# A change to a kernel

A Trainium2 kernel in raw Bass. Each change is traced through the code before it is run; then its result is given, and at the end why.

## The inputs

The reference program's inputs, by name, type and shape:

~~~text
x: float32 [4, 512, 256]
ctx_768: float32 [4, 1601, 192]
L0_attn_w_r: float32 [256, 256]
L0_attn_w_k: float32 [256, 256]
L0_attn_w_v: float32 [256, 256]
L0_attn_w_g: float32 [256, 256]
L0_attn_w_o: float32 [256, 256]
L0_attn_time_maa_k: float32 [256]
L0_attn_time_maa_v: float32 [256]
L0_attn_time_maa_r: float32 [256]
L0_attn_time_maa_g: float32 [256]
L0_attn_time_decay: float32 [16]
L0_attn_time_faaaa: float32 [16]
L0_attn_ln_g: float32 [256]
L0_attn_ln_b: float32 [256]
L0_xattn_W_d2v: float32 [256, 192]
L0_xattn_b_d2v: float32 [256]
L0_xattn_W_img: float32 [256, 256]
L0_xattn_b_img: float32 [256]
L0_xattn_W_txt: float32 [256, 256]
L0_xattn_b_txt: float32 [256]
L0_xattn_W_att0: float32 [128, 256]
L0_xattn_b_att0: float32 [128]
L0_xattn_W_att1: float32 [128, 256]
L0_xattn_b_att1: float32 [128]
L0_xattn_W_f1: float32 [1024, 512]
L0_xattn_b_f1: float32 [1024]
L0_xattn_W_f2: float32 [256, 1024]
L0_xattn_b_f2: float32 [256]
L0_ffn_Wg: float32 [256, 8]
L0_ffn_gamma: float32 [8, 256]
L0_ffn_beta: float32 [8, 256]
L0_ffn_W1: float32 [8, 256, 1024]
L0_ffn_b1: float32 [8, 1024]
L0_ffn_W2: float32 [8, 1024, 256]
L0_ffn_b2: float32 [8, 256]
L1_attn_W_qkv: float32 [768, 256]
L1_attn_b_qkv: float32 [768]
L1_attn_W_proj: float32 [256, 256]
L1_attn_b_proj: float32 [256]
L1_attn_gamma: float32 [256]
L1_attn_beta: float32 [256]
L1_xattn_Wq: float32 [256, 256]
L1_xattn_bq: float32 [256]
L1_xattn_Wk: float32 [192, 256]
L1_xattn_bk: float32 [256]
L1_xattn_Wv: float32 [192, 256]
L1_xattn_bv: float32 [256]
L1_xattn_Wo: float32 [256, 256]
L1_xattn_bo: float32 [256]
L1_ffn_wqkv: float32 [2, 256, 1536]
L1_ffn_q_scale: float32 [2, 64]
L1_ffn_k_scale: float32 [2, 64]
L1_ffn_wo: float32 [2, 512, 256]
L1_ffn_ln_g: float32 [2, 256]
L1_ffn_ln_b: float32 [2, 256]
L1_ffn_w1: float32 [2, 256, 1364]
L1_ffn_b1: float32 [2, 1364]
L1_ffn_w2: float32 [2, 682, 256]
L1_ffn_b2: float32 [2, 256]
~~~

## The kernel

This version passes the check below. Parts that the changes do not touch are left out, as marked.

~~~python
from collections import namedtuple
from contextlib import ExitStack
import numpy as np
import concourse.bass as bass
from concourse import mybir
F32 = mybir.dt.float32
BF16 = mybir.dt.bfloat16
ALU = mybir.AluOpType
ACT = mybir.ActivationFunctionType
AX = mybir.AxisListType
P = 128
B, T, D = 4, 512, 256
NTOK = B * T
TILES = NTOK // P
TPB = T // P
HALVES = D // P
# ... lines 17 to 19 left out
KT = -(-S2 // P)
KLAST = S2 - (KT - 1) * P
ROUND = 12582912.0
NE, FF = 8, 1024
H0, N0 = 16, 16
HX, NX = 8, 32
HL, NL = 8, 64
# ... lines 27 to 104 left out
        self.done = m.emptied[bank], m.uses[bank]
# ... lines 106 to 109 left out
class Machine:
# ... lines 111 to 116 left out
    def signals(self, names, first=0):
        names = names.split()
        while len(self.lines) < first + len(names):
            sem = self.ctx.enter_context(self.nc.semaphore("signal%d" % len(self.lines)))
            self.lines.append([sem, 0])
        return namedtuple("Signals", names)(*[Signal(line) for line in self.lines[first:first + len(names)]])
    def banks(self, steps, banks, signalled=True):
# ... lines 124 to 133 left out
def mingle(main, side):
    steps, done = [], 0
    for n, step in enumerate(main):
        want = len(side) * (n + 1) // len(main)
        steps += [step] + side[done:want]
        done = want
    return steps
def flat(steps):
    return [label for step in steps for label in step]
def ordinals(plan):
    seen, at = {}, {}
    for step in plan:
        seen[step[0]] = at[step] = seen.get(step[0], 0) + 1
    return at
def norm_dve(m, s, nth, src, dst, tiles, eps_col=0):
# ... lines 149 to 155 left out
    v.wait_ge(*s.deviation(nth))
    v.reciprocal(m.rstd[:, a:b], m.std[:, a:b]).then_inc(*s.v_step.up())
    v.wait_ge(*s.v_step.now())
    for i in tiles:
        v.tensor_scalar(dst[:, i, :], src[:, i, :], m.mv[:, i, 0:1], m.rstd[:, i:i + 1],
                        ALU.subtract, ALU.mult).then_inc(*s.normed.up())
def norm_act(m, s, nth, tiles, eps_col=0):
    act = m.nc.scalar
    a, b = tiles[0], tiles[-1] + 1
    act.wait_ge(*s.variance(len(tiles) * nth))
# ... lines 166 to 174 left out
def rwkv_plan():
# ... lines 176 to 181 left out
        steps = []
# ... lines 183 to 188 left out
    def finish(b):
# ... lines 190 to 193 left out
    plan = flat(first[0:3]) + [("tables",)] + flat(first[3:])
    for b in range(B):
        side = finish(b - 1) if b else []
# ... lines 197 to 199 left out
def rwkv(m):
    nc = m.nc
    with ExitStack() as ctx:
        sb = lambda name, shape, dt=F32: ctx.enter_context(nc.sbuf_tensor(name, list(shape), dt))
        ring = lambda name, n, shape: [sb("%s%d" % (name, i), shape) for i in range(n)]
        t = {"w_" + n: sb("w_" + n, [P, HALVES, D]) for n in "rkvgo"}
        t.update(rate_row=sb("rate_row", [P, H0]), rate_col=sb("rate_col", [P, 2]),
                 nrate_row=sb("nrate_row", [P, H0]), nrate_col=sb("nrate_col", [P, 2]),
                 wmat=sb("decay_mask", [P, H0, P]), wkey=sb("key_decay", [P, H0]),
                 wquery=sb("query_decay", [P, 2, P]), wstate=sb("state_decay", [P, 2]))
# ... lines 210 to 215 left out
        t.update(sq=sb("sq_ch", [P, HALVES, T]), std=sb("g_std", [P, TPB * H0]), wide=sb("g_wide", [P, TPB * D]), head4=sb("head_of_half", [P, 4]))
        plan = rwkv_plan()
# ... lines 218 to 223 left out
        kinds = {k for k, _ in general}
        steps = []
        for step in plan:
# ... lines 227 to 234 left out
        use.update(m.banks([p for p in plan if p[0] == "open"], (4,), signalled=False))
# ... lines 236 to 240 left out
        last = [use["channels", B - 1, 0].done, use["channels", B - 1, 1].done, s.headed.now()]
        settle(m, last)
def settle(m, last):
    nc = m.nc
    for e in (nc.tensor, nc.vector, nc.scalar, nc.gpsimd, nc.sync):
        for wait in last:
# ... lines 247 to 260 left out
def rwkv_pe(m, s, t, plan, at, use):
# ... lines 262 to 265 left out
    for step in plan:
        kind = step[0]
        if kind in ("receptance", "key", "gate"):
# ... lines 269 to 278 left out
        elif kind in ("key_tok", "value"):
# ... lines 280 to 292 left out
        elif kind == "open":
# ... lines 294 to 296 left out
            state = t["state"][(TPB * b + c) % 2]
# ... lines 298 to 317 left out
        elif kind == "score":
            b, c, h = step[1:]
            nth = at["heads", b, c, h]
            if (c, h) == (0, 0):
                pe.wait_ge(*use["key", b, 1].done)
            pe.wait_ge(*s.headed(nth))
# ... lines 324 to 380 left out
        elif kind == "channels":
            b, = step[1:]
            pe.wait_ge(*s.normed(TPB * b + TPB))
            for h in range(HALVES):
                turn_pe(m, use["channels", b, h], m.x_tok, b, h)
def rwkv_dve(m, s, t, plan, at, use):
# ... lines 387 to 392 left out
    for step in plan:
        kind = step[0]
# ... lines 395 to 400 left out
        elif kind == "mix":
# ... lines 402 to 405 left out
            if n > 2:
                old, c = users[(n - 3) % 4]
                v.wait_ge(*use[old, (n - 3) // 4, c].full)
# ... lines 409 to 438 left out
        elif kind == "open":
            b, c = step[1:]
            if c < TPB - 1:
                u = use["outer", b, c]
                outer = t["outer"][c % 2]
                old, new = t["state"][(TPB * b + c) % 2], t["state"][(TPB * b + c + 1) % 2]
# ... lines 445 to 479 left out
        elif kind == "gated":
            b, h = step[1:]
            y = t["y_ch"][b % 2][:, h, :]
            v.wait_ge(*use["spread", b, h].done)
# ... lines 484 to 492 left out
        elif kind == "norm":
            b, = step[1:]
            v.wait_ge(*use["project", b, 1].done)
# ... lines 496 to 501 left out
def rwkv_act(m, s, t, plan, at, use):
# ... lines 503 to 505 left out
    for step in plan:
        kind = step[0]
        if kind == "tables":
# ... lines 509 to 517 left out
            act.activation(t["wkey"][:], t["nrate_row"][:], ACT.Exp, scale=m.const("left")).then_inc(*s.decays.up())
        elif kind in ("receptance", "key", "gate"):
# ... lines 520 to 547 left out
        elif kind == "product":
            b, c, q = step[1:]
            u = use["open", b, c]
            if q == 3:
                if b > 1 and c == 0:
                    act.wait_ge(*use["project", b - 2, 1].full)
# ... lines 554 to 562 left out
        elif kind == "variance":
            b, = step[1:]
            act.wait_ge(*use[step].full)
            act.activation(t["std"][:], use[step].ap[:, 0:TPB * H0], ACT.Sqrt, scale=1.0 / N0, bias=m.eps[:, 2:3]).then_inc(*use[step].free)
        elif kind == "invert":
            b, = step[1:]
            if b:
                for h in range(HALVES):
                    act.wait_ge(*use["spread", b - 1, h].full)
# ... lines 572 to 583 left out
def rwkv_pool(m, s, t, plan, at, use):
# ... lines 585 to 587 left out
    for step in plan:
        kind = step[0]
# ... lines 590 to 607 left out
        elif kind == "open":
            b, c = step[1:]
            if c == 0:
# ... lines 611 to 613 left out
                g.memset(t["state"][(TPB * b) % 2][:], 0.0).then_inc(*s.zeroed.up())
# ... lines 615 to 622 left out
    plan = [("score", layer, 0, 0), ("score", layer, 0, 1), ("exp", layer, 0)]
# ... lines 624 to 634 left out
def bitnet(m):
    nc = m.nc
    with ExitStack() as outer:
        sb = lambda name, shape, dt=F32, ctx=outer: ctx.enter_context(nc.sbuf_tensor(name, list(shape), dt))
# ... lines 639 to 646 left out
        steps = [("peak", 3), ("spread", 3), ("sum", 0)] + [("text", g, o) for g in range(4) for o in range(HALVES)]
# ... lines 648 to 664 left out
                steps += [("channels", tile // 4 - 1, h) for h in range(HALVES)]
# ... lines 666 to 715 left out
def peak_pe(m, s, t, use, nth, slot):
    pe = m.nc.tensor
    u = use["peak", slot]
    pe.wait_ge(*s.peak(nth))
# ... lines 720 to 742 left out
def ternary_dve(m, s, t, use, weights, nth, tmp):
# ... lines 744 to 751 left out
    for name, p, c, w in weights:
        j = slice(WID[name], WID[name] + 1)
        ins = v.tensor_scalar(t["wscale"][:, j], u.ap[:, j], 1.0 / (p * c * w), 1e-5, ALU.mult, ALU.max)
        ins.then_inc(*(u.free if name == weights[-1][0] else s.v_step.up()))
# ... lines 756 to 880 left out
def bitnet_weights_sp(m, s, t, use):
    sp, dram = m.nc.sync, m.dram
    sp.wait_ge(*use["values", 1, B - 1, 12].full)
    for name, p, c, w in LARGE:
        sp.dma_start(t["raw_" + name][0:p], dram["bn_" + name].rearrange("(c p) o -> p c o", p=p)).then_inc(*s.f_loaded.up(16))
def bitnet_attention_pe(m, s, t, use, layer, plan):
# ... lines 887 to 908 left out
    pe.wait_ge(*use["values", layer, B - 1, 12].done)
    for step in plan:
        kind = step[0]
# ... lines 912 to 964 left out
            v.scalar_tensor_tensor(t["values"][0:rows, b, g:g + cnt, :], u.ap[0:rows, 0:cnt * P].rearrange("p (a d) -> p a d", d=P),
                                   sc[0:rows], brow[0:rows].unsqueeze(1).to_broadcast([rows, cnt, P]),
                                   ALU.mult, ALU.add).then_inc(*u.free)
# ... lines 968 to 972 left out
    for step in plan:
        kind = step[0]
# ... lines 975 to 1027 left out
    for step in plan:
        kind = step[0]
# ... lines 1030 to 1049 left out
def bitnet_ffn_pe(m, s, t, use):
    pe = m.nc.tensor
    done = 8 + 96
# ... lines 1053 to 1070 left out
    for tile in range(TILES):
# ... lines 1072 to 1078 left out
        if tile % 4 == 3 and tile > 4:
            g = tile // 4 - 1
            pe.wait_ge(*s.normed(TPB * g + TPB))
            for h in range(HALVES):
                turn_pe(m, use["channels", g, h], m.x_tok, g, h)
    pe.wait_ge(*s.normed(TILES))
# ... lines 1085 to 1137 left out
def bitnet_ffn_act(m, s, t, use):
# ... lines 1139 to 1144 left out
    for b in range(B):
        for ft in range(8):
            u = use["hidden", b, ft]
            act.wait_ge(*u.full)
            act.activation(t["hid"][:, ft, b * T:(b + 1) * T], u.ap, ACT.Relu, scale=t["s_out"][:, 5:6],
# ... lines 1150 to 1159 left out
def bitnet_channels_act(m, use, g):
    u = use["channels", g, 0]
    m.nc.scalar.wait_ge(*u.full)
    m.nc.scalar.copy(m.x_ch[:, 0, g * BANK:(g + 1) * BANK], u.ap).then_inc(*u.free)
PAIRS = 2
SLOT = 2 * P
SLOTS = PAIRS * NTOK // SLOT + NE - 1
# ... lines 1167 to 1170 left out
def slots_plan():
    plan = [("turn", 0)]
    for j in range(SLOTS):
        for q in range(4):
            plan.append(("first", j, q))
            if q == 1 and j + 1 < SLOTS:
                plan.append(("turn", j + 1))
        if j < B:
            plan += [("gates", j)] + [("residual", tile) for tile in group(j)]
        if j:
            plan.append(("second", j - 1))
# ... lines 1182 to 1186 left out
def experts(m):
    nc = m.nc
    with ExitStack() as ctx:
        sb = lambda name, shape, dt=F32: ctx.enter_context(nc.sbuf_tensor(name, list(shape), dt))
        t = dict(w1=sb("moe_w1", [P, NE, 2, HALVES, FF], BF16), w2=sb("moe_w2", [P, NE, 2, 8, D], BF16),
# ... lines 1192 to 1196 left out
                 count=sb("tile_count", [P, NE]), base=sb("tile_base", [P, NE]), owner=sb("tile_owner", [P, SLOTS]),
# ... lines 1198 to 1202 left out
        t.update(raw=[raw[:, 0:1024], raw[:, 1024:2048], m.x_ch[:, 1, 0:1024], m.x_ch[:, 1, 1024:2048]],
                 hat=rows, value=[quarter(raw[:], n) for n in range(2)], act=[quarter(raw[:], 2 + n) for n in range(2)],
                 x_in=[quarter(flat_rows, n) for n in range(3)], y_out=[quarter(flat_rows, 3 + n) for n in range(2)],
                 gates=flat_rows[0:NE, 5 * BANK:6 * BANK],
                 x=[flat_rows[:, (6 + n) * BANK:(7 + n) * BANK].bitcast(BF16).rearrange("p (x h c) -> p x h c", x=2, h=HALVES)
                    for n in range(2)],
# ... lines 1209 to 1211 left out
        s = m.signals("g_loaded raw0_loaded raw1_loaded raw2_loaded raw3_loaded padded v_step top_shifted top_exp gated counted "
                      "variance deviation normed split_high low_pool low_dve addressed owned x0_loaded x1_loaded x2_loaded "
                      "in_high in_low h_high h_low stored0 stored1 combined")
        moved = m.signals("scattered back0 back1 back2 back3 back4 back5 back6 back7", first=70)
        plan = slots_plan()
        steps = [("gate",), ("place",)] + [p for p in plan]
        steps += [("channels", g, h) for g in range(B) for h in range(HALVES)]
# ... lines 1219 to 1224 left out
        settle(m, [use["channels", B - 1, h].done for h in range(HALVES)])
# ... lines 1226 to 1268 left out
    for step in plan:
        kind, j = step[:2]
# ... lines 1271 to 1275 left out
def experts_pe(m, s, t, use, plan):
# ... lines 1277 to 1287 left out
    before, every = t["seen"][0][:, EARLY - 1:EARLY + TILES - 1, :], t["seen"][0][:, EARLY + TILES - 1, :]
# ... lines 1289 to 1298 left out
    for step in plan:
        kind, j = step[:2]
# ... lines 1301 to 1348 left out
    for g in range(B):
        pe.wait_ge(*s.normed(TILES + TPB * g + TPB))
        for h in range(HALVES):
            turn_pe(m, use["channels", g, h], m.x_tok, g, h)
def experts_dve(m, s, moved, t, use, plan):
# ... lines 1354 to 1389 left out
    count, base, place = t["count"], t["base"], t["place"]
    tiny = m.x_ch[:, 0, 0:NE * NE].rearrange("p (a b) -> p a b", b=NE)
    v.wait_ge(*u.full)
    v.tensor_scalar(count[:], u.ap[:, TILES * NE:(TILES + 1) * NE], 1.0 / SLOT, 0.498, ALU.mult, ALU.add).then_inc(*s.v_step.up())
    v.wait_ge(*s.v_step.now())
    v.tensor_scalar(count[:], count[:], ROUND, ROUND, ALU.add, ALU.subtract).then_inc(*s.v_step.up())
    v.wait_ge(*s.v_step.now())
    v.tensor_tensor(tiny, m.const("lower").rearrange("p (a b) -> p a b", b=NE), count[:].unsqueeze(1).to_broadcast([P, NE, NE]),
# ... lines 1398 to 1403 left out
    v.tensor_tensor(count[:], count[:], base[:], ALU.add).then_inc(*s.v_step.up())
    v.wait_ge(*u.done)
    pairs = [P, PAIRS, TILES, NE]
    spread = m.x_ch[:, 0, 1024:1024 + PAIRS * TILES * NE].rearrange("p (k t e) -> p k t e", k=PAIRS, e=NE)
    v.tensor_tensor(spread, chosen[:], place[:].unsqueeze(1).to_broadcast(pairs), ALU.mult).then_inc(*s.v_step.up())
    v.wait_ge(*s.v_step.now())
    v.tensor_reduce(t["slot"][:], spread, AX.X, ALU.add).then_inc(*s.v_step.up())
# ... lines 1411 to 1415 left out
    v.tensor_tensor(tall, m.const("ramp")[:, 0:SLOTS].unsqueeze(2).to_broadcast(grid), count[:].unsqueeze(1).to_broadcast(grid),
# ... lines 1417 to 1451 left out
    v.tensor_tensor(spread, chosen[:], gate[:].unsqueeze(1).to_broadcast(pairs), ALU.mult).then_inc(*s.v_step.up())
    v.wait_ge(*s.v_step.now())
    v.tensor_reduce(t["weight"][:], spread, AX.X, ALU.add).then_inc(*s.v_step.up())
    v.tensor_scalar(gsum[:], gsum[:], 1.0, None, ALU.add).then_inc(*s.v_step.up())
    v.wait_ge(*s.v_step.now())
    for step in plan:
        kind, j = step[:2]
# ... lines 1459 to 1491 left out
def experts_act(m, s, t, use, plan):
    act = m.nc.scalar
    def split(p):
        src, high, low = piece(t, p)
        act.wait_ge(*raw_loaded(s, p)(16 * (p // RAWS + 1)))
        act.copy(high, src).then_inc(*s.split_high.up())
    split(0)
    split(1)
    act.wait_ge(*s.top_shifted(1))
    act.activation(t["sc"][:], t["sc"][:], ACT.Exp).then_inc(*s.top_exp.up())
    for p in range(2, 6):
        split(p)
    act.wait_ge(*s.variance(TILES))
    act.activation(m.std[:], m.mv[:, :, 1], ACT.Sqrt, bias=m.eps[:, 1:2]).then_inc(*s.deviation.up())
    for p in range(6, PIECES):
        split(p)
    for step in plan:
        kind, j = step[:2]
        u = use[step]
        if kind == "turn":
# ... lines 1512 to 1514 left out
            for h in range(HALVES):
                ins = act.activation(t["value"][j % 2][:, h, :], u.ap[:, h * SLOT:(h + 1) * SLOT], ACT.Identity,
                                     scale=t["gamma"][:, j, h:h + 1], bias=t["beta"][:, j, h:h + 1])
# ... lines 1518 to 1541 left out
def experts_pool(m, s, moved, t):
# ... lines 1543 to 1548 left out
    g.wait_ge(*s.normed(TILES))
# ... lines 1550 to 1553 left out
            g.indirect_dma_start(m.dram["slots_in"], to, t["hat"][:, tile, :], None).then_inc(*moved.scattered.up(16))
    for j in range(SLOTS):
        x = t["x"][j % 2]
        g.wait_ge(*s.in_high(j + 1))
        g.tensor_tensor(x[:, 1], t["value"][j % 2], x[:, 0], ALU.subtract).then_inc(*s.in_low.up())
        for q in range(4):
            n, hidden, f = 4 * j + q, t["hidden"][j % 2], slice(2 * q, 2 * q + 2)
            g.wait_ge(*s.h_high(n + 1))
            g.tensor_tensor(hidden[:, 1, f, :], t["act"][n % 2], hidden[:, 0, f, :], ALU.subtract).then_inc(*s.h_low.up())
    for j in range(SLOTS - 2, SLOTS):
        g.wait_ge(*stored(s, j)(16 * (j // 2 + 1)))
    for tile in range(TILES):
        for k in range(PAIRS):
            where = bass.IndirectOffsetOnAxis(ap=t["slot_i"][:, k, tile:tile + 1], axis=0)
# ... lines 1568 to 1606 stand in the diff
def value_steps(b):
    return [("value", b, kt) for kt in range(0, KT, 2)]
def linear_attention(m, kept):
    nc = m.nc
    with ExitStack() as ctx:
        sb = lambda name, shape, dt=F32: ctx.enter_context(nc.sbuf_tensor(name, list(shape), dt))
        ring = lambda name, n, shape: [sb("%s%d" % (name, i), shape) for i in range(n)]
        t = dict(wqkv=sb("la_wqkv", [P, HALVES, 3 * D]), wproj=sb("la_wproj", [P, HALVES, D]), q=ring("la_q", 2, [P, HALVES, T]),
                 low=ring("la_min", 2, [P, BANK]), kv=ring("la_kv", 2, [P, 2 * D]), k_phi=ring("la_k", 2, [P, TPB, D]),
                 v_tok=ring("la_v", 2, [P, TPB, HALVES, P + 1]), kvd=ring("la_kvd", 2, [P, HALVES, CV]), den=ring("la_den", 2, [P, H0]),
                 o_tok=ring("la_o", 2, [P, TPB, D]), o_ch=sb("la_oc", [P, HALVES, T]),
                 rg=ring("la_rg", 2, [P, HALVES, T]), **kept)
        t.update(q_hl=sb("xa_q_hl_l", [P, 2, HALVES, T], BF16), x_hl=sb("xa_x_hl_l", [P, 2, HALVES, T], BF16),
                 k_room=ring("xa_k_hl", 2, [P, S2]))
        t["k_hl"] = [room[:].bitcast(BF16).rearrange("p (x s) -> p x s", x=2) for room in t["k_room"]]
        t["w_f"] = t["k_room"][1][:, 0:6 * D].rearrange("p (n d) -> p n d", d=D)
        s = m.signals("w_loaded rg_stored rg0_loaded rg1_loaded rg2_loaded rg3_loaded v_step variance deviation normed ones "
                      "low raised phi v_copied scaled closed joined xw_loaded ctx_loaded k_stored0 k_stored1 w_high w_low c_split a_low b_low "
                      "in_high v_ones x_high x_low q_high q_stored")
        plan = linear_plan()
        nth = {p: n + 1 for n, p in enumerate(p for p in plan if p[0] in ("root", "root_last"))}
        steps = []
        for step in plan:
            if step[0] in ("q", "kv", "state", "read", "project"):
                steps.append(step)
            elif step[0] in ("regroup", "channels"):
                steps += [step + (h,) for h in range(HALVES)]
        use = m.banks(steps, (4, 5, 6, 7))
        use.update(m.banks([p for p in plan if p[0] in ("keys", "value", "queries")], (0, 2)))
        linear_sp(m, s, t, use, plan)
        linear_pe(m, s, t, use, plan, nth)
        linear_dve(m, s, t, use, plan, nth)
        linear_act(m, s, t, use, plan, nth)
        linear_pool(m, s, t, plan, use)
        settle(m, [use["channels", B - 1, h].done for h in range(HALVES)] + [use["value", AHEAD - 1, KT - 1].done]
               + [s.q_stored.now(), s.a_low.now(), s.b_low.now(), s.k_stored0.now(), s.k_stored1.now(), s.v_ones.now()])
def linear_sp(m, s, t, use, plan):
# ... lines 1644 to 1653 left out
    for step in plan:
        kind, b = step[0], step[-1]
        if kind == "asked":
            for c in range(HALVES):
                sp.wait_ge(*use["queries", b, c].done)
            asked_sp(m, t["q_hl"][:], b).then_inc(*s.q_stored.up(16))
        elif kind == "regroup":
            oc = t["o_ch"]
            sp.wait_ge(*use["regroup", b, 1].done)
            for hd in range(H0):
                sp.dma_start(dram["regroup"][b, :, :, hd, :].rearrange("s v m -> v s m"),
# ... lines 1665 to 1667 left out
            if b > 1:
                sp.wait_ge(*use["project", b - 2, TPB - 1].full)
            sp.dma_start(t["rg"][b % 2][:], dram["regroup"][b].rearrange("(g s) v h m -> (s v) g (h m)", g=2)).then_inc(*loaded[b].up(16))
        elif kind == "context" and b < AHEAD:
# ... lines 1672 to 1691 left out
def linear_pe(m, s, t, use, plan, nth):
# ... lines 1693 to 1696 left out
    for step in plan:
        kind, b = step[:2] if len(step) > 1 else (step[0], None)
        if kind in PREPARED:
# ... lines 1700 to 1706 left out
        elif kind == "kv":
# ... lines 1708 to 1713 left out
        elif kind == "state":
            u = use["state", b]
# ... lines 1716 to 1723 left out
        elif kind == "read":
            n, u = step[2], use[step]
            pe.wait_ge(*use["state", b].done)
# ... lines 1727 to 1730 left out
            ins.then_inc(*u.fill)
        elif kind == "regroup":
            pe.wait_ge(*use["read", b, TPB - 1].done)
            for h in range(HALVES):
                u = use["regroup", b, h]
                pe.wait_ge(*u.empty)
                for n in range(TPB):
                    ins = pe.transpose(u.ap[:, n * P:(n + 1) * P], t["o_tok"][b % 2][:, n, h * P:(h + 1) * P], m.const("ident"))
                ins.then_inc(*u.fill)
        elif kind == "project":
            n, u = step[2], use[step]
            pe.wait_ge(*loaded[b](16))
            pe.wait_ge(*u.empty)
            for h in range(HALVES):
# ... lines 1745 to 1751 stand in the diff
    return m.x_ch[:, :, b * T:(b + 1) * T].rearrange("p h (q d) -> p h q d", d=D)
def over_tiles(m, name):
    return m.row(name).unsqueeze(1).unsqueeze(1).to_broadcast([P, HALVES, HALVES, D])
def linear_dve(m, s, t, use, plan, nth):
    v = m.nc.vector
    for n in range(2):
        v.memset(t["v_tok"][n][:, :, :, P:P + 1], 1.0).then_inc(*s.ones.up())
    for step in plan:
        kind, b = step[:2] if len(step) > 1 else (step[0], None)
        if kind in PREPARED:
            prepare_dve(m, s, t, use, step, 0)
        elif kind == "q":
            c, u, q = step[2], use[step], t["q"][b % 2]
# ... lines 1765 to 1769 left out
        elif kind == "kv":
            n, u = step[2], use[step]
            low, kv = t["low"][n % 2], t["kv"][n % 2]
# ... lines 1773 to 1775 left out
            v.tensor_tensor(kv[:], u.ap, m.row("la_bkv"), ALU.add).then_inc(*u.free)
            v.wait_ge(*u.done)
            v.tensor_scalar(low[:, 0:D], kv[:, 0:D], 0.0, None, ALU.min).then_inc(*s.low.up())
            if n == 0 and b > 1:
                v.wait_ge(*use["state", b - 2].full)
            v.wait_ge(*s.raised(6 * b + 2 + n + 1))
            v.scalar_tensor_tensor(t["k_phi"][b % 2][:, n, :], kv[:, 0:D], 0.0, low[:, 0:D], ALU.max, ALU.add).then_inc(*s.phi.up())
        elif kind == "state":
            u, kvd = use["state", b], t["kvd"][b % 2]
            if b > 1:
                v.wait_ge(*use["read", b - 2, TPB - 1].full)
# ... lines 1787 to 1792 left out
        elif kind == "read":
            n, u, ot = step[2], use[step], t["o_tok"][b % 2]
            den = t["den"][n % 2]
            if b > 1 and n == 0:
                v.wait_ge(*use["regroup", b - 2, 1].full)
# ... lines 1798 to 1808 left out
        elif kind == "project":
# ... lines 1810 to 1812 left out
        elif kind == "spread":
            for n in range(TPB):
                v.wait_ge(*use["project", b, n].done)
            linear_spread(m, s, [projected(m, b)[:, n // 2, n % 2, :] for n in range(TPB)], b)
        elif kind == "scale":
            linear_scale(m, s, [projected(m, b)[:, n // 2, n % 2, :] for n in range(TPB)], b, nth["root", b])
            v.wait_ge(*s.normed.now())
            v.tensor_tensor(projected(m, b), projected(m, b), over_tiles(m, "la_gamma"), ALU.mult).then_inc(*s.scaled.up())
        elif kind == "close":
# ... lines 1822 to 1826 left out
        elif kind == "finish":
            linear_scale(m, s, [m.x_tok[:, i, :] for i in group(b)], b, nth["root_last", b])
        elif kind == "channels":
# ... lines 1830 to 1839 left out
def linear_scale(m, s, tiles, b, nth):
    v = m.nc.vector
    v.wait_ge(*s.deviation(nth))
# ... lines 1843 to 1846 left out
    ins.then_inc(*s.normed.up())
def linear_act(m, s, t, use, plan, nth):
    act = m.nc.scalar
    act.wait_ge(*s.ones(2))
    for step in plan:
        kind, b = step[:2] if len(step) > 1 else (step[0], None)
        if kind in PREPARED:
            prepare_act(m, s, t, use, step, 0)
        elif kind == "q":
            c, u = step[2], use[step]
            low = t["low"][c]
            if b > 1 and c == 0:
                act.wait_ge(*use["read", b - 2, TPB - 1].full)
# ... lines 1860 to 1862 left out
        elif kind == "kv":
            n = step[2]
            low, kv = t["low"][n % 2], t["kv"][n % 2]
            if b > 1 and n == 0:
                act.wait_ge(*use["state", b - 2].full)
# ... lines 1868 to 1870 left out
            act.copy(t["v_tok"][b % 2][:, n, :, 0:P], kv[:, D:2 * D].rearrange("p (h c) -> p h c", c=P)).then_inc(*s.v_copied.up())
        elif kind == "regroup":
# ... lines 1873 to 1875 left out
            for h in range(HALVES):
                u = use["regroup", b, h]
                act.wait_ge(*u.full)
                act.copy(oc[:, h, :].rearrange("p (s m) -> p s m", s=N0), u.ap.rearrange("p (m s) -> p s m", s=N0)).then_inc(*u.free)
        elif kind in ("root", "root_last"):
            tiles = slice(b * TPB, (b + 1) * TPB)
            act.wait_ge(*s.variance(nth[step]))
            act.activation(m.std[:, tiles], m.mv[:, tiles, 1], ACT.Sqrt, bias=m.eps[:, 0:1]).then_inc(*s.deviation.up())
        elif kind == "channels":
            bitnet_channels_act(m, use, b)
def linear_pool(m, s, t, plan, use):
    g = m.nc.gpsimd
    for n in range(AHEAD):
        g.memset(t["v"][n][:, :, :, NX:VC], 1.0).then_inc(*s.v_ones.up())
    g.wait_ge(*s.v_ones.now())
    for step in plan:
        kind, b = step[:2] if len(step) > 1 else (step[0], None)
        if kind == "parts":
# ... lines 1894 to 1896 left out
        elif kind == "x_split":
            split_pool(m, s, t, use, b)
        elif kind == "scale":
            g.wait_ge(*s.scaled(b + 1))
            g.tensor_tensor(projected(m, b), projected(m, b), over_tiles(m, "la_beta"), ALU.add).then_inc(*s.closed.up())
PREPARED = ("weights", "parts", "context", "keys", "rows", "value", "x_split", "queries", "asked")
# ... lines 1903 to 1909 left out
def prepare_pe(m, s, t, use, step, first):
    pe, kind = m.nc.tensor, step[0]
    if kind == "queries":
# ... lines 1913 to 1946 left out
def prepare_dve(m, s, t, use, step, first):
    v, kind = m.nc.vector, step[0]
    if kind == "weights":
# ... lines 1950 to 1952 left out
    elif kind == "queries":
# ... lines 1954 to 1957 left out
    elif kind == "context":
# ... lines 1959 to 1977 left out
def prepare_act(m, s, t, use, step, first):
    act, kind = m.nc.scalar, step[0]
    if kind == "weights":
# ... lines 1981 to 1983 left out
    elif kind == "x_split":
        b, = step[1:]
        if b > first:
            for c in range(HALVES):
                act.wait_ge(*use["queries", b - 1, c].full)
        if first == 0:
            for h in range(HALVES):
                act.wait_ge(*use["channels", b, h].done)
        act.copy(t["x_hl"][:, 0], m.x_ch[:, :, b * T:(b + 1) * T]).then_inc(*s.x_high.up())
    elif kind == "queries":
# ... lines 1994 to 1999 left out
    elif kind == "parts":
# ... lines 2001 to 2013 left out
def split_pool(m, s, t, use, b, first=0):
    g = m.nc.gpsimd
    g.wait_ge(*s.x_high(b - first + 1))
    if b > first:
        for c in range(HALVES):
            g.wait_ge(*use["queries", b - 1, c].full)
# ... lines 2020 to 2026 left out
HU = 2
# ... lines 2028 to 2042 left out
def cross_plan():
# ... lines 2044 to 2047 left out
    maxima.append(("subtract", UNITS_X - 1))
    unit, lead = len(maxima) // UNITS_X, 3 * len(maxima) // UNITS_X // 2
    rest = key_steps(AHEAD) + [("x_split", AHEAD)] + value_steps(AHEAD) + [("queries", AHEAD, c) for c in range(HALVES)] + [("asked", AHEAD)]
    plan = rest[:2] + mingle(maxima[:lead], rest[2:])
    maxima = maxima[lead:]
    late = {}
    for u in range(UNITS_X):
        end = KT * u + KT - 1 + BEHIND
        late.setdefault(end + 1, []).append(("gather", u))
        late.setdefault(end + 3, []).append(("fold", u))
        if u % UPB == UPB - 1:
            for lag, what in ((5, ("turn",)), (7, ("out", 0)), (8, ("out", 2)), (10, ("spread",)), (12, ("scale",)), (15, ("channels",))):
                late.setdefault(end + lag, []).append((what[0], u // UPB) + what[1:])
    done = 0
    for k in range(STEPS + BEHIND + 16):
        if 0 <= k - BEHIND < STEPS:
            plan.append(("product", k - BEHIND))
        plan += late.get(k, [])
        if k < STEPS:
            plan.append(("pair", k))
            if k % KT == KT - 1 and k // KT + 3 < UNITS_X:
                plan.append(("load", k // KT + 3))
        upto = min(len(maxima), unit * (k + 1) // KT)
        plan += maxima[done:upto]
        done = max(done, upto)
    return plan
def cross_attention(m, kept):
    nc = m.nc
    with ExitStack() as ctx:
        sb = lambda name, shape, dt=F32: ctx.enter_context(nc.sbuf_tensor(name, list(shape), dt))
        ring = lambda name, n, shape, dt=F32: [sb("%s%d" % (name, i), shape, dt) for i in range(n)]
        t = dict(wo=sb("xa_wo", [P, HALVES, D]), k_rows=ring("xa_key_rows", 3, [ROWS_X, HU, S2], BF16),
                 q_rows=ring("xa_query_rows", 3, [ROWS_X, HU, T], BF16), v=kept["v"] + [sb("xa_values%d" % n, [P, KT, HX, VC]) for n in range(AHEAD, B)],
                 **{n: kept[n] for n in ("wk", "wv", "wq", "c_high", "c_low", "c_both")},
                 maxes=ring("xa_max", 2, [P, TPB * HU, 2]), peak=ring("xa_peak", 2, [P, TPB * HU]),
                 parts=ring("xa_parts", 2, [P, TPB, 2, HU], BF16), parts_t=ring("xa_parts_t", 2, [2 * HU, T], BF16),
                 ident_b=sb("xa_ident_b", [P, P], BF16), o_rows=ring("xa_o_rows", 2, [LAST_X, T]), rsum=ring("xa_rsum", 2, [P, HU, TPB]))
        work, spare = sb("xa_work", [P, EXPS * HU * T]), kept["ctx_f"][:].rearrange("p x s -> p (x s)")
        t.update(exps=[work[:, n * HU * T:(n + 1) * HU * T].rearrange("p (a q) -> p a q", a=HU) for n in range(EXPS)],
                 o_tok=[spare[:, n * TPB * D:(n + 1) * TPB * D].rearrange("p (n d) -> p n d", d=D) for n in range(2)],
                 o_ch=spare[:, 2 * TPB * D:2 * TPB * D + HALVES * T].rearrange("p (h q) -> p h q", h=HALVES))
        t.update(k_hl=[work[:, n * S2:(n + 1) * S2].bitcast(BF16).rearrange("p (x s) -> p x s", x=2) for n in range(2)])
        q_room, x_room = (work[:, n:n + HALVES * T].bitcast(BF16).rearrange("p (x h q) -> p x h q", x=2, h=HALVES)
                          for n in (2 * S2, 2 * S2 + HALVES * T))
        t.update(q_hl=q_room, x_hl=x_room)
        s = m.signals("wo_loaded k_stored0 k_stored1 rows0 rows1 rows2 max0 max1 max2 v_step variance deviation normed "
                      "ones zeroed biased cut x_high x_low in_high multiplied q_high q_stored")
        plan = cross_plan()
        wide, use = [], {}
        for p in plan:
            if p[0] in ("queries", "keys", "value", "maximum", "pair", "subtract", "out"):
                wide.append(p)
            elif p[0] in ("turn", "channels"):
# ... lines 2101 to 2112 left out
        settle(m, [use["channels", B - 1, h].done for h in range(HALVES)])
# ... lines 2114 to 2117 left out
def cross_sp(m, s, t, use, plan):
# ... lines 2119 to 2133 left out
    for step in plan:
        kind = step[0]
        if kind == "asked":
            for c in range(HALVES):
                sp.wait_ge(*use["queries", AHEAD, c].done)
            asked_sp(m, t["q_hl"], AHEAD).then_inc(*s.q_stored.up(16))
# ... lines 2140 to 2152 left out
def cross_pe(m, s, t, use, plan):
    pe = m.nc.tensor
    for step in plan:
        kind = step[0]
        if kind in PREPARED:
            prepare_pe(m, s, t, use, step, AHEAD)
# ... lines 2159 to 2179 left out
        elif kind == "pair":
# ... lines 2181 to 2185 left out
            if k == 0:
                pe.wait_ge(*s.ones(3 + B - AHEAD))
# ... lines 2188 to 2238 left out
        elif kind == "channels":
            b, = step[1:]
            pe.wait_ge(*s.normed(b + 1))
            for h in range(HALVES):
                turn_pe(m, use[step + (h,)], m.x_tok, b, h)
def cross_dve(m, s, t, use, plan):
    v = m.nc.vector
    v.tensor_copy(t["ident_b"][:], m.const("ident")).then_inc(*s.v_step.up())
    for step in plan:
        kind = step[0]
        if kind in PREPARED:
# ... lines 2250 to 2255 left out
        elif kind == "cut":
            n, = step[1:]
            peak, parts = t["peak"][n % 2], t["parts"][n % 2]
# ... lines 2259 to 2263 left out
            v.tensor_scalar(parts[:, :, 0, :], grid, -1.0, None, ALU.mult).then_inc(*s.v_step.up())
            v.wait_ge(*s.v_step.now())
            v.scalar_tensor_tensor(parts[:, :, 1, :], grid, -1.0, parts[:, :, 0, :], ALU.mult, ALU.subtract).then_inc(*s.cut.up())
# ... lines 2267 to 2307 left out
        elif kind == "scale":
# ... lines 2309 to 2315 left out
            ins.then_inc(*s.normed.up())
def cross_act(m, s, t, use, plan):
    act = m.nc.scalar
    for step in plan:
        kind = step[0]
        if kind in PREPARED:
            prepare_act(m, s, t, use, step, AHEAD)
        elif kind == "pair":
# ... lines 2324 to 2333 left out
            act.activation(t["exps"][k % EXPS][0:rows], u.wide[0:rows].rearrange("p (m q) -> p m q", q=T),
                           ACT.Exp, scale=1.0 / float(np.sqrt(np.float32(NX)))).then_inc(*u.free)
# ... lines 2336 to 2366 left out
def cross_pool(m, s, t, use, plan):
    g = m.nc.gpsimd
    for step in plan:
        kind = step[0]
        if kind == "x_split":
# ... lines 2372 to 2381 left out
            g.wait_ge(*s.ones(3 + B - AHEAD))
# ... lines 2383 to 2391 left out
def windowed_plan():
    def project(u):
        steps = [("project", u, w, which) for w in range(WU) for which in range(3)]
        following = [("split", u + 1)] if u + 1 < UNITS_W else []
        return steps[:4] + following + steps[4:] + [("invert", u)]
    def rotate(u):
        order = [(u, w, which) for w in range(WU) for which in range(2)]
        steps = []
# ... lines 2400 to 2404 left out
    plan = [("split", 0)] + project(0) + rotate(0) + project(1)
    tail, last = [], []
    for u in range(UNITS_W):
        main = []
        for w in range(WU):
            main += [("score", u, w)] + tail[0:1] + [("softmax", u, w)] + tail[1:2] + last
            last, tail = tail[2:], [("flip", u, w), ("combine", u, w), ("output", u, w)]
# ... lines 2412 to 2429 left out
def windowed_attention(m, layer, w1, outer):
    nc = m.nc
    with ExitStack() as ctx:
        sb = lambda name, shape, dt=F32: ctx.enter_context(nc.sbuf_tensor(name + "_l%d" % layer, list(shape), dt))
# ... lines 2434 to 2444 left out
        plan = windowed_plan()
        steps, use = [], {}
# ... lines 2447 to 2480 left out
def attention_pe(m, s, t, use, plan):
    pe = m.nc.tensor
    for step in plan:
        kind, u = step[:2]
# ... lines 2485 to 2537 left out
        elif kind == "combine":
# ... lines 2539 to 2542 left out
            pe.wait_ge(*use["project", u, w, 2].done)
# ... lines 2544 to 2562 left out
def attention_dve(m, s, t, use, plan, layer, outer):
# ... lines 2564 to 2572 left out
    for n, name in ((0, "q_scale"), (2, "k_scale")):
        scale = m.row(name, layer * NL, (layer + 1) * NL)
        wide = lambda a, w: a.unsqueeze(1).to_broadcast([P, TPB, w])
        v.tensor_tensor(tab[:, :, n, :], tab[:, :, n, :], wide(scale, NL), ALU.mult).then_inc(*s.tables.up())
# ... lines 2577 to 2579 left out
    for step in plan:
        kind, u = step[:2]
# ... lines 2582 to 2650 left out
def flip_out(m, t, use, u, w, turn):
# ... lines 2652 to 2656 left out
    for g, blocks in enumerate(flips(u, w)):
        if g % 2 == turn:
            b, x0, count = use["flip", u, w, g], blocks[0][0], 4 // (2 - a)
            engine.wait_ge(*b.full)
            copy(t["pt"][n % 2][:, x0:x0 + count, a:2, :], b.ap.rearrange("p (x c q) -> p x c q", x=count, q=P)).then_inc(*b.free)
def attention_act(m, s, t, use, plan):
# ... lines 2663 to 2666 left out
    for step in plan:
        kind, u = step[:2]
        if kind == "split":
            c0 = u * WU * P
            if u > 1:
                act.wait_ge(*use["project", u - 2, WU - 1, 2].full)
# ... lines 2673 to 2675 left out
        elif kind == "project":
# ... lines 2677 to 2687 left out
            if which == 1:
                for k in range(2):
                    act.wait_ge(*use["project", u, w, k].done)
# ... lines 2691 to 2711 left out
        elif kind == "softmax":
# ... lines 2713 to 2719 left out
            for x in range(2):
                act.wait_ge(*s.peaks(2 * n + x + 1))
                for i in range(4 * x, 4 * x + 4):
                    ins = act.activation(t["p"][n % 2][:, i, lo:2 * P], scores[:, i, :], ACT.Exp, bias=t["peak"][n % 2][:, i:i + 1],
                                         scale=8.0, accum_out=t["total"][n % 2][:, i:i + 1])
# ... lines 2725 to 2735 left out
def attention_pool(m, s, t, use, plan):
    g = m.nc.gpsimd
    heads3 = lambda a: a.rearrange("p (h c) -> p h c", c=NL)
    for step in plan:
        kind, u = step[:2]
        if kind == "split":
            c0, x = u * WU * P, t["x"][u % 2]
            if u > 1:
                g.wait_ge(*use["project", u - 2, WU - 1, 2].full)
# ... lines 2745 to 2759 left out
def ffn_plan(layer):
    plan = [("normalise", 0)] + [("split1", h) for h in range(HALVES)] + [("transpose", 0), ("normalise", 1)]
    plan += [("split2", n) for n in range(2)]
    second = lambda g: [[("second", g, 0)], [("second", g, 1)] + ([("norm", g)] if layer else [])]
    for g in range(B):
        side = second(g - 1) if g else []
# ... lines 2766 to 2770 left out
def gated_ffn(m, layer, w1_f32, outer):
    nc = m.nc
    with ExitStack() as ctx:
        sb = lambda name, shape, dt=F32: ctx.enter_context(nc.sbuf_tensor(name + "_f%d" % layer, list(shape), dt))
# ... lines 2775 to 2783 left out
        plan = ffn_plan(layer)
        steps = []
# ... lines 2786 to 2798 left out
def ffn_sp(m, s, t, layer, outer):
# ... lines 2800 to 2803 left out
    if layer:
# ... lines 2805 to 2807 left out
        for g in range(B):
            tiles = slice(TPB * g, TPB * (g + 1))
            sp.wait_ge(*s.normed(TPB * (g + 1)))
# ... lines 2811 to 2815 left out
    for step in plan:
        kind, g = step[:2]
# ... lines 2818 to 2866 left out
    for step in plan:
        kind, g = step[:2]
# ... lines 2869 to 2926 left out
    for step in plan:
        kind, g = step[:2]
# ... lines 2929 to 2971 left out
    for step in plan:
        kind, g = step[:2]
# ... lines 2974 to 2999 left out
def build(nc, dram):
# ... lines 3001 to 3005 left out
    dram["regroup"] = nc.dram_tensor("regroup", (B, N0, N0, H0, T // N0), F32, kind="Internal").ap()
    with ExitStack() as ctx:
        m = Machine(nc, dram, ctx)
        sb = lambda name, shape: ctx.enter_context(nc.sbuf_tensor(name, list(shape), F32))
        m.psum = ctx.enter_context(nc.psum_tensor("psum", [P, 8, BANK], F32))
        m.x_tok, m.x_ch = sb("x_tok", [P, TILES, D]), sb("x_ch", [P, HALVES, NTOK])
# ... lines 3012 to 3079 left out
~~~

## The check

Each version is built for the chip and then run in the instruction-level simulator with its race detector on. The run must end, and the outputs must be finite and agree with the reference within bounds. A version can fail by a data race, a semaphore race, a deadlock, NaN or inf, wrong values, a read of memory that it has not written, or a refusal by the build. The simulator fills memory that was never written with NaN and refuses most reads of bytes that still belong to an earlier tile.

## Change 1, to the kernel above

~~~diff
--- before.py
+++ after.py
@@ -1568,39 +1568,29 @@
             g.indirect_dma_start(t["back"][:, k, tile, :], None, m.dram["slots_out"], where).then_inc(*came_back(moved, tile).up(16))
 CV = P + 8
 def linear_plan():
-    gap = [("gap",)]
-    inputs = lambda b: [("q", b, c) for c in range(HALVES)] + [("kv", b, n) for n in range(TPB)] if 0 <= b < B else []
-    project = lambda b: [("project", b, n) for n in range(TPB)] if b >= 0 else []
-    only = lambda b, *kinds: [(kind, b) for kind in kinds] if b >= 0 else []
-    queries = lambda b: [("queries", b, c) for c in range(HALVES)] + [("asked", b)] if 0 <= b < AHEAD else []
-    split = lambda b: only(b, "x_split") if b < AHEAD else []
-    steps = inputs(0)[:2] + gap + inputs(0)[2:4] + gap + inputs(0)[4:] + gap
+    inputs = lambda b: [[("q", b, c) for c in range(HALVES)] + [("kv", b, n) for n in range(TPB)]]
+    read = lambda b: [[("state", b)], [("read", b, n) for n in range(TPB)]]
+    project = lambda b: [[("project", b, n) for n in range(TPB)] + [("spread", b), ("root", b), ("scale", b)]]
+    close = lambda b: [[("close", b), ("root_last", b), ("finish", b)]]
+    regroup, channels, split = lambda b: [[("regroup", b)]], lambda b: [[("channels", b)]], lambda b: [[("x_split", b)]]
+    queries = lambda b: [[("queries", b, c) for c in range(HALVES)] + [("asked", b)]]
+    pieces = inputs(0)
     for b in range(B):
-        new, old, older = inputs(b + 1), b - 1, b - 2
-        steps += [("state", b)] + new[:1] + only(older, "finish") + new[1:2] + gap + new[2:3] + only(older, "channels") + project(old)
-        steps += new[3:4] + gap + split(older) + only(old, "spread") + new[4:5] + gap + new[5:] + queries(older) + gap + only(old, "root")
-        for n in range(TPB):
-            steps += [("read", b, n)] + (only(old, "scale") if n == 0 else only(old, "close") if n == 2 else [])
-        steps += gap + gap + [("regroup", b)] + gap + only(old, "root_last")
-    last, old = B - 1, B - 2
-    steps += only(old, "finish") + gap + only(old, "channels") + gap + split(old) + gap + project(last) + gap + only(last, "spread")
-    steps += queries(old) + gap + only(last, "root") + gap + only(last, "scale") + gap + only(last, "close") + gap
-    steps += only(last, "root_last") + gap + only(last, "finish") + gap + only(last, "channels")
-    side = [("weights",)]
+        pieces += inputs(b + 1) if b + 1 < B else []
+        pieces += read(b)
+        pieces += project(b - 1) if b else []
+        pieces += regroup(b)
+        pieces += channels(b - 3) if b > 2 else []
+        pieces += close(b - 2) if b > 1 else []
+    pieces += channels(B - 3) + split(0) + close(B - 2) + queries(0) + split(1) + project(B - 1) + queries(1) + close(B - 1)
+    pieces += channels(B - 2) + split(2) + channels(B - 1) + queries(2)
+    side = [[("weights",)]]
     for b in range(AHEAD):
         values = value_steps(b)
-        side += ([("parts", b)] if b == 0 else []) + [("context", b)] + key_steps(b) + values[:4] + [("parts", b + 1)] + values[4:]
-    side.append(("context", AHEAD))
-    gaps, done, plan = steps.count(("gap",)), 0, []
-    for step in steps:
-        if step != ("gap",):
-            plan.append(step)
-        else:
-            gaps -= 1
-            upto = done + -(-(len(side) - done) // (gaps + 1))
-            plan += side[done:upto]
-            done = upto
-    return plan
+        steps = ([("parts", b)] if b == 0 else []) + [("context", b)] + key_steps(b) + values[:4] + [("parts", b + 1)] + values[4:]
+        side += [[step] for step in steps]
+    side.append([("context", AHEAD)])
+    return flat(pieces[:2] + mingle(pieces[2:], side))
 AHEAD = B - 1
 def key_steps(b):
     return flat([[("keys", b, o, c0) for c0 in range(0, S2, 2 * BANK)] + [("rows", b, o)] for o in range(HALVES)])
@@ -1745,7 +1735,7 @@
                 ins = pe.matmul(u.ap[:, 0:D], t["rg"][b % 2][:, h, n * P:(n + 1) * P], t["wproj"][:, h, :], start=h == 0, stop=h == 1)
             ins.then_inc(*u.fill)
         elif kind == "channels":
-            pe.wait_ge(*s.normed(2 * b + 2))
+            pe.wait_ge(*s.normed(nth["root_last", b]))
             for h in range(HALVES):
                 turn_pe(m, use["channels", b, h], m.x_tok, b, h)
 def projected(m, b):
~~~

### Trace

1. Diff, in order.
 - Hunk 1 rewrites `linear_plan`. It becomes lists of pieces joined by `mingle` and `flat`, with no `("gap",)`. Labels are kept and their order changes. It touches the rotation of banks 4 to 7 and of 0 and 2, rings indexed `b % 2`, single buffers `o_ch`, `x_hl` and `q_hl`, `x_ch` regions, and the counts of `variance`, `deviation` and `normed`.
 - Hunk 2: PE's "channels" wait goes from `s.normed(2 * b + 2)` to `s.normed(nth["root_last", b])`.

2. Nesting of lists. `inputs(b)` returns a list holding one list of labels, and `read(b)` two such lists. `pieces[:2]` is [inputs(0), inputs(1)]. `side` is a list of one-label lists; `key_steps(b)` and `value_steps(b)` are flat, and `[[step] for step in steps]` wraps each label. `mingle` does `steps += [step] + side[done:want]`, so the depth stays two, and `flat` gives labels. At the last main piece `want = len(side)`, so no side step is lost. `("weights",)` is handled by `if len(step) > 1 else`.

3. Main order by hand:
 - Start: in0, in1, state0, read0, regroup0.
 - b=1: in2, state1, read1, project0 with spread0 root0 scale0, regroup1.
 - b=2: in3, state2, read2, project1 group, regroup2, close0 group.
 - b=3: state3, read3, project2 group, regroup3, channels0, close1 group.
 - Tail: channels1, split0, close2, queries0, split1, project3, queries1, close3, channels2, split2, channels3, queries2.
 Each label for b = 0..3 occurs once, with split and queries for 0..2 as `AHEAD` is 3. None is missing or doubled.

4. Is the count of `normed` right? `linear_scale` ends with one `ins.then_inc(*s.normed.up())`. Calls on DVE run scale0, scale1, finish0, scale2, finish1, finish2, scale3, finish3, giving 1 to 8. `nth` numbers root0=1, root1=2, root_last0=3, root2=4, root_last1=5, root_last2=6, root3=7, root_last3=8. Channels waits at 3, 5, 6, 8, exactly the finishes. The old 2, 4, 6, 8 would have passed early for b=0 and 1, which is what hunk 2 addresses. `linear_pe` receives `nth`, and the key is in it.

5. `variance` and `deviation`: ACT waits `s.variance(nth[step])`, DVE waits `s.deviation(nth)` with the same dictionary. Spread and close precede their root in the same order, so the n-th statistic meets the n-th root. The body of `linear_spread` is left out; the per-root numbering fits one increment per call. `m.std[:, tiles]` for b is rewritten by root_last only after close(b), which follows scale(b), on DVE.

6. `scaled` and `closed`: scale runs in order b = 0..3, once each; Pool waits `s.scaled(b + 1)`. With no reordering between batches, the count is right. The close lines are left out. Close(b) comes at least one piece after scale(b) in the plan, so Pool's add is earlier in plan order.

7. Input rings with in1 directly after in0. Batch 1 writes `k_phi[1]`, `v_tok[1]` and `q[1]`, untouched by batch 0. in2 writes slot 0: DVE `if n == 0 and b > 1: v.wait_ge(*use["state", b - 2].full)` needs state0, earlier on PE; ACT has the same wait, and for q `use["read", 0, 3].full`, also earlier. in3 needs state1 and read1, which stand in the b=1 block before it.

8. `low` and `kv` across the newly adjacent kv(0,3) and q(1,0): can q(1,0) overwrite `low[0]` while kv(0,2) uses it? DVE waits `s.raised(6 * b + 2 + n + 1)` before its last read, so ACT has finished with `low[0]`; raised for kv(0,3) is 6, and q(1,c) gives 7 and 8, so six per batch still holds. On DVE the whole of kv(0,3) lies between, with its `v.wait_ge(*u.done)`, whose increment is on a DVE instruction issued after kv(0,2)'s last read. The q lines on DVE are left out; the same two-apart reuse occurs between kv(0,0) and kv(0,2). No printed line gives a hazard.

9. State, read, regroup. `kvd[b % 2]` waits read b-2 `full`; `o_tok[b % 2]` waits regroup b-2 `full`; both producers are earlier. SP for regroup(b) waits `use["project", b - 2, TPB - 1].full`: at b=2, project0 stands in the b=1 block; at b=3, project1 in the b=2 block. PE project(b) waits `loaded[b](16)`, issued by SP at regroup(b): regroup0 precedes project0, and regroup3 precedes project3. Load waits are counted on the full 16, as the DMA page of the Trainium skill asks.

10. `x_ch` regions. `projected(m, b)` overlies the layer's input of batch b. PE reads it in in(b), long before project(b) on the same in-order queue, and DVE writes it only after the project matmul is full. Channels(b) overwrites it after `normed` of finish(b), which follows close(b)'s read on DVE and Pool's add. Channels0 comes after close0, channels1 after close1, channels2 after close2 and close3, channels3 after close3. Every wait points backwards.

11. Splits and queries. ACT x_split waits `use["channels", b, h].done` for both halves: channels0 before split0, channels1 before split1, channels2 immediately before split2. `x_hl` is rewritten only past `use["queries", b - 1, c].full`, on ACT and on Pool alike; queries0 before split1, queries1 before split2. asked(b) waits queries `done`. `q_hl`'s reuse wait is left out, and asked(b-1) still precedes queries(b). `("weights",)` is the first side step, mingled near state0, far ahead of queries0. The side list keeps its own order, so `k_hl`, context and `w_f` keep their relations.

12. Could a cycle form over banks? `use` is built from the same plan all engines follow, and each use is filled and emptied inside its own label, so a bank wait always points to an earlier label. Within a label, kv's exchange low to raised to phi goes one way. A cycle needs a wait on a later label; steps 7 to 11 found none.

13. `settle` waits channels(3), the last value step, and `q_stored.now()`, which covers queries2 though it is now the last main label, since SP waited for its evacuation. Buffers freed afterwards have no printed user left.

14. Weighing. The riskiest new access is the read of `x_tok` at channels0 and channels1, after `normed` took an uneven order; `s.normed(nth["root_last", b])` closes it. Next is the newly adjacent `low` reuse, closed by the `raised` wait as far as printed. What remains is a count in a left-out line that assumed the former order. The forecast is that the version passes.

Verdict before the run: it passes the check (chance of passing: 88 in 100).

### Result

The version passed the check. It also gave the right result on a Trainium2 chip.

## Why change 1 passed

A near version failed with a data race:

~~~text
RaceCondition: Single-core race (core 0)
WRITE(x_tok) without proper synchronization with prior op READ(x_tok) which is PE instruction #5058, but this WRITE is only synchronized with PE instructions through #5047.
Prior Instruction I-17273 :  PE Matmult wait:S[bank_emptied6]>=166 out=[dt.float32@psum_set+3072:[[4096, 128], [1, 128]]] in=[dt.float32@const_set:[[1130, 128], [1, 128]], dt.float32@x_tok_set+1024:[[4096, 128], [1, 128]]] start_tensor_calc=True stop_tensor_calc=True is_transpose=True tile_size=(128, 128) tile_position=(0, 0) 
[cut]
~~~

From that version to this one:

~~~diff
--- before.py
+++ after.py
@@ -1736,5 +1736,5 @@
             ins.then_inc(*u.fill)
         elif kind == "channels":
-            pe.wait_ge(*s.normed(2 * b + 2))
+            pe.wait_ge(*s.normed(nth["root_last", b]))
             for h in range(HALVES):
                 turn_pe(m, use["channels", b, h], m.x_tok, b, h)
~~~

The new plan is sound mainly because of `pe.wait_ge(*s.normed(nth["root_last", b]))`. `linear_scale` increments `normed` once per call, and the new DVE order is scale0, scale1, finish0, scale2, finish1, finish2, scale3, finish3. The finishes therefore stand at counts 3, 5, 6 and 8, and those are the numbers of `root_last`.

The near version kept `2 * b + 2`, which gives 2, 4, 6 and 8. Batches 2 and 3 get the same values either way. Batch 0 would pass at 2. However, PE first runs regroup3, which waits `use["read", b, TPB - 1].done`, and DVE issues that evacuation after finish0. Batch 1 has no such cover: channels1 follows channels0 on PE with only close1 between them in the main order, and 4 is met by scale2.

The message fits this. The PE read starts at `x_tok_set+1024`, and 1024 / 256 is tile 4, the first tile of batch 1. The unordered WRITE is likely DVE's closing work on that batch; the message is cut before naming it. The rule comes from the message and the code: the read and the write of `x_tok` need an order; in `normed` a count reached by finish1 gives it, and the 4 met by scale2 does not.

In the order before the change, each finish was the second increment of its batch, so `2 * b + 2` was exact there.

The trace in hindsight. Step 4 decided it: it listed the eight increments and matched 3, 5, 6, 8 to the finishes. Its remark that the old values "would have passed early for b=0 and 1" holds for the count alone; in the near version regroup3's wait still orders channels0, so channels1 is the exposed read, and step 14 likewise credits one line for both. The pass settles, for the simulator's run, the doubts left on omitted lines: `linear_spread`'s increments (step 5), the close lines (step 6), the q reuse of `low` (step 8) and the `q_hl` reuse wait (step 11). The chip run gave the right result but does not prove each ordering.

To carry over. When a plan's steps are reordered across batches, list every increment of a shared counter in the new order and check that each formula-based wait still lands on its own producer; then see which early waits another wait on that engine covers.
